# A change to a kernel

A Trainium2 kernel in raw Bass for eight cores. Each change is traced through the code before it is run; then its result is given, and at the end why.

## The inputs

The reference program's inputs, by name, type and shape, before any split over the cores:

~~~text
L0_attn_x: float32 [16, 1024, 256]
L0_attn_W_ret: float32 [256, 256]
L0_attn_b_ret: float32 [256]
L0_attn_ln1_scale: float32 [256]
L0_attn_ln1_bias: float32 [256]
L0_attn_W1: float32 [256, 1024]
L0_attn_b1: float32 [1024]
L0_attn_W2: float32 [1024, 256]
L0_attn_b2: float32 [256]
L0_attn_ln2_scale: float32 [256]
L0_attn_ln2_bias: float32 [256]
L0_ffn_W_fc: float32 [1024, 256]
L0_ffn_ln_w: float32 [1024]
L0_ffn_ln_b: float32 [1024]
L0_ffn_W_proj: float32 [256, 1024]
~~~

## The kernel

This version passes the check below. Parts that the changes do not touch are left out, as marked.

~~~python
from contextlib import ExitStack
import concourse.bass as bass
from concourse import mybir
F32 = mybir.dt.float32
F16 = mybir.dt.float16
U32 = mybir.dt.uint32
ALU = mybir.AluOpType
ACT = mybir.ActivationFunctionType
AX_X = mybir.AxisListType.X
P = 128
H = 256
F = 1024
KC = H // P
FC = F // P
TILES = 4
# ... lines 16 to 22 left out
NORM_SCALE = 2.0 ** 10
PART_SCALE = 2.0 ** 14
GATE_SCALE = 2.0 ** 6
EPS = 1e-5
COLUMNS, _next = {}, 0
for _name, _width in (("b_ret", KC), ("s1", KC), ("bias1", KC), ("b1", FC), ("ln_w", FC), ("ln_b", FC)):
    COLUMNS[_name] = (_next, _next + _width)
    _next += _width
N_COLUMNS = _next
# ... lines 32 to 46 stand in the diff
VARIANCE_AT, CENTRE_AT, OUT_AT = 1, 2, {2: (3, 4), 3: (3, 5)}
OUT_FIRST_AT = (1, 2)
PARTS_AT = 5
def preln_retention_ffn_ternary_kernel(nc, x, W_ret, W1, W2, W_fcT, W_projT, columns, b_rows, out):
# ... lines 51 to 58 left out
    with ExitStack() as ctx:
        def sb(name, shape, dt=F32):
            return ctx.enter_context(nc.sbuf_tensor(name, shape, dt))
        def sem(name):
            return ctx.enter_context(nc.semaphore(name))
        wret_hi, wret_lo = sb("wret_hi", [P, KC, H], F16), sb("wret_lo", [P, KC, H], F16)
        w1_hi, w1_lo = sb("w1_hi", [P, KC, F], F16), sb("w1_lo", [P, KC, F], F16)
        w2_hi, w2_lo = sb("w2_hi", [P, FC, H], F16), sb("w2_lo", [P, FC, H], F16)
        qfc = sb("qfc", [P, KC, F], F16)
        qproj = sb("qproj", [P, FC, H], F16)
        wret_raw, w1_raw = sb("wret_raw", [P, KC, H]), sb("w1_raw", [P, KC, F])
        wfc_raw, wproj_raw = sb("wfc_raw", [P, KC, F]), sb("wproj_raw", [P, FC, H])
        cols = sb("cols", [P, N_COLUMNS])
        bret_half, b1_full, gate_col = sb("bret_half", [P, KC]), sb("b1_full", [P, FC]), sb("gate_col", [P, FC])
        rows = sb("rows", [P, len(ROWS), H])
        cs_row, bp_row = sb("cs_row", [P, H]), sb("bp_row", [P, H])
        def column(name):
            return cols[:, slice(*COLUMNS[name])]
        s1_row, hbias_row, b2_row, s2_row, bias2_row = (rows[:, n] for n in range(len(ROWS)))
        ident, ones = sb("ident", [P, P]), sb("ones", [P, P])
        halves = sb("halves", [P, TOK])
# ... lines 80 to 86 stand in the diff
        sq_sum, sq_all = sb("sq_sum", [P, 8]), sb("sq_all", [P, 8])
        root, pow2, ipow2, part_inv = (sb(n, [P, 8]) for n in ("root", "pow2", "ipow2", "part_inv"))
        w1_inv, w1s_total = sb("w1_inv", [P, KC]), sb("w1s_total", [P, 1])
        ret_scale, w1_scale, w2_scale, gate_back, lnb_back = (
            sb(n, [P, 1]) for n in ("ret_scale", "w1_scale", "w2_scale", "gate_back", "lnb_back"))
        lnb_scaled, rest = sb("lnb_scaled", [P, FC]), sb("rest", [P, 2 * FC])
# ... lines 93 to 106 left out
        scratch = [work[:, 4 * n:4 * n + 4].rearrange("p c n -> p (c n)") for n in range(2)]
        g_sum = [work[:, 2 * n:2 * n + 2] for n in range(2)]
        x0_of = [x0, z, x0, x0]
        x1_of = [x1[:, 0], x1[:, 1], wproj_raw[:, 0:TILES], w1_raw[:, 0].rearrange("p (t n) -> p t n", n=H)]
        x2T_second = w1_raw[:, 1].bitcast(F16).rearrange("p (h c n) -> p h c n", h=2, n=TOK)
# ... lines 112 to 114 left out
        w1_product = y[:].rearrange("p s t n -> p s (t n)")
        w2_junk = g2T_hi[:].rearrange("p c n -> p (c n)").bitcast(F32)
        VARIANCE = {"x": (NORM_SCALE ** -2, EPS * NORM_SCALE ** -2), "h": (NORM_SCALE ** -2, EPS),
                    "z": (1.0, EPS), "1": (NORM_SCALE ** -2, EPS * NORM_SCALE ** -2)}
        parts = wret_raw[:].rearrange("p c n -> p (c n)").bitcast(F16).rearrange("p (c m) -> p c m", m=P)
        part_rows = w1_raw[:, 0, 0:H]
        pick_cs, pick_bp = w1_raw[:, 0, H:H + P], w1_raw[:, 0, H + P:2 * H]
        LN = ("x", "h", "z", "1")
        bn = {n: sb(f"bn_{n}", [P, TILES, 6]) for n in LN}
        mv = {n: sb(f"mv_{n}", [P, TILES, 2]) for n in LN}
        var_eps = {n: sb(f"var_eps_{n}", [P, TILES]) for n in LN + ("g",)}
        neg_mean = {n: sb(f"neg_mean_{n}", [P, TILES]) for n in LN}
# ... lines 127 to 131 left out
        front = [ctx.enter_context(nc.psum_tensor(f"front{j}", [P, HALF], F32)) for j in range(2)]
# ... lines 133 to 136 left out
        def ring_banks(first):
            return [ring[first][:], ring[first + 1][:]]
        def transposed_to(last_x2=False):
            return [bank[:].rearrange("p t d -> p (t d)") for bank in acc] if last_x2 else [bank[:] for bank in front]
        def totals_of(b, n):
            return (acc[n][:, 0] if b == LAST - 1 else front[n])[:, 0:TILES]
        b1_sums, w2_sums, abs_sums_all = acc[1][:, 0, 0:FC], acc[1][:, 0, FC:FC + 3], acc[0][:, 0, 0:2]
        loaded = {n: sem(f"loaded_{n}") for n in ("W_ret", "W1", "W2", "W_fc", "W_proj", "cols", "rows")}
        constants = sem("constants")
        sums_ret, sums_w1, sums_w2, sums_abs = (sem(n) for n in ("sums_ret", "sums_w1", "sums_w2", "sums_abs"))
        squares_w1 = sem("squares_w1")
        totals_ret, totals_w1, totals_w2, totals_abs = (
            sem(n) for n in ("totals_ret", "totals_w1", "totals_w2", "totals_abs"))
        dve_setup = sem("dve_setup")
        ret_scaled, w1_scaled, w2_scaled = sem("ret_scaled"), sem("w1_scaled"), sem("w2_scaled")
# ... lines 152 to 158 stand in the diff
        parts_zeroed, parts_ready, picks_ready = sem("parts_zeroed"), sem("parts_ready"), sem("picks_ready")
        part_sums, parts_copied, part_totals, ternary_rows_ready = (
            sem(n) for n in ("part_sums", "parts_copied", "part_totals", "ternary_rows_ready"))
        x_first = [sem("x_first0"), sem("x_first1")]
        x_loaded, y_stored = [sem("x_loaded0"), sem("x_loaded1")], [sem("y_stored0"), sem("y_stored1")]
        bn_done = {n: sem(f"bn_done_{n}") for n in LN}
        st_ready = {n: sem(f"st_ready_{n}") for n in LN}
        eps_added = {n: sem(f"eps_added_{n}") for n in LN + ("g",)}
        rs_done = {n: sem(f"rs_done_{n}") for n in LN + ("g",)}
        x0_ready, xbias_ready = sem("x0_ready"), sem("xbias_ready")
        x0_transposed, x0_hi, x0_lo = sem("x0_transposed"), sem("x0_hi"), sem("x0_lo")
        gates_ready, tanh_ready, scan_ready = sem("gates_ready"), sem("tanh_ready"), sem("scan_ready")
        ret_back, hs_ready = sem("ret_back"), sem("hs_ready")
        xhat_ready, hmul_done, hres_ready = sem("xhat_ready"), sem("hmul_done"), sem("hres_ready")
        xh_transposed, xh_hi, xh_lo = sem("xh_transposed"), sem("xh_hi"), sem("xh_lo")
        up1, gelu1, g1_hi, g1_lo = sem("up1"), sem("gelu1"), sem("g1_hi"), sem("g1_lo")
        down1, z_ready = sem("down1"), sem("z_ready")
        zn_done, zmul_done, z_shifted, x1_ready = (sem(n) for n in ("zn_done", "zmul_done", "z_shifted", "x1_ready"))
        x2_ready, x1b_ready, gback_ready = sem("x2_ready"), sem("x1b_ready"), sem("gback_ready")
        x2_transposed, x2_hi, x2_lo = sem("x2_transposed"), sem("x2_hi"), sem("x2_lo")
        up2, gelu2 = sem("up2"), sem("gelu2")
        g2_hi, g2_lo, squared = sem("g2_hi"), sem("g2_lo"), sem("squared")
        g_started, g_added, sq_added = sem("g_started"), sem("g_added"), sem("sq_added")
        g_totals, sq_totals, g_means, g_diff = (
            sem(n) for n in ("g_totals", "sq_totals", "g_means", "g_diff"))
        down2, centred, y_ready = sem("down2"), sem("centred"), sem("y_ready")
        x0_first = sem("x0_first")
# ... lines 186 to 198 left out
        def statx_at(k):
            return {0: STATX0_AT, 1: STATX1_AT}.get(k, STATX_AT)
# ... lines 201 to 211 left out
        def _(sp):
# ... lines 213 to 216 left out
            def weight(dst, src, name):
                sp.dma_start(dst, src.rearrange("(c p) d -> p c d", p=P)).then_inc(loaded[name], 16)
            for j in range(2):
                sp.dma_start(x_in[:, 0, 2 * j:2 * j + 2], tokens(x_flat, 0, 2 * j, 2)).then_inc(x_first[j], 16)
            weight(wret_raw[:], W_ret, "W_ret")
            weight(w1_raw[:], W1, "W1")
            load(1)
            weight(w2_raw, W2, "W2")
# ... lines 225 to 231 stand in the diff
                    load(k + 3)
                if runs(k - 2):
                    b = k - 2
                    step = store_tiles(b)
# ... lines 236 to 242 left out
        def _(pool):
            pool.memset(warm[:], 1.0).then_inc(constants, 1)
            pool.memset(ones[:], 1.0).then_inc(constants, 1)
            pool.memset(ident[:], 0.0).then_inc(constants, 1)
            pool.wait_ge(constants, 3)
            pool.affine_select(out=ident[:], in_=ident[:], compare_op=ALU.not_equal, fill=1.0,
                               base=0, pattern=[[-1, P]], channel_multiplier=1).then_inc(constants, 1)
# ... lines 250 to 265 stand in the diff
            def normalise(dst, src, n, done, first=0):
                for t in range(first, TILES):
                    last = pool.tensor_scalar(dst[:, t], src[:, t], neg_mean[n][:, t:t + 1],
                                              rstd[n][:, t:t + 1], ALU.add, ALU.mult)
# ... lines 270 to 287 stand in the diff
                    .then_inc(gback_ready, 1)
            def add_bias(b):
                pool.tensor_tensor(x_bias[:, b % 2], x_in[:, b % 2], over_tiles(bias2_row), ALU.add)\
                    .then_inc(xbias_ready, 1)
            def add_square(b, c):
# ... lines 293 to 296 left out
                pool.tensor_tensor(total, total, square[:, square_home(b, c)], ALU.add).then_inc(sq_added, 1)
# ... lines 298 to 300 left out
            def residual(b):
                pool.wait_ge(xhat_ready, nth(b, 1, 1))
                pool.tensor_tensor(h_res[:, b % 2], xhat[:], over_tiles(s1_row), ALU.mult).then_inc(hmul_done, 1)
                pool.wait_ge(hmul_done, nth(b, 1, 1))
                pool.tensor_tensor(h_res[:, b % 2], h_res[:, b % 2], over_tiles(hbias_row), ALU.add)\
                    .then_inc(hres_ready, 1)
            def x2_out(b):
                inverse_root("1", b)
                normalise(x2, x1_of[b], "1", x2_ready)
            def add_row(b):
# ... lines 311 to 313 left out
                pool.tensor_tensor(x1_of[b], x1_of[b], over_tiles(bp_row), ALU.add).then_inc(x1b_ready, 1)
            def pick_rows():
                pool.wait_ge(b1_ready, 1)
# ... lines 317 to 325 left out
            def z_to_x1(k):
                pool.wait_ge(zmul_done, k)
                pool.tensor_tensor(x1_of[k], x1_of[k], x_bias[:, k % 2], ALU.add).then_inc(x1_ready, 1)
# ... lines 329 to 363 left out
            def second_layers():
# ... lines 365 to 376 left out
                for c in range(1, squares_added(LAST) + 1):
                    add_square(LAST, c)
                    if c == 1:
                        gate_roots(2)
# ... lines 381 to 397 stand in the diff
            first_layers()
            second_layers()
        @block.scalar
        def _(act):
            act.dma_start(cols[:], columns).then_inc(loaded["cols"], 16)
            act.wait_ge(constants, 2)
            act.activation(warm_act[:], ones[:, 0:1], ACT.Gelu_apprx_tanh)
            def high_parts(b, dst, transposed, done, banks=transposed_to()):
                for m in range(KC):
                    act.wait_ge(transposed, nth(b, KC, m + 1))
                    act.activation(dst[:, m], banks[m], ACT.Copy).then_inc(done, 1)
            def gates_tanh(b):
                for m in range(KC):
# ... lines 411 to 420 stand in the diff
                raw = (wfc_raw, wproj_raw)[n]
                chunks = raw.shape[1] // 2
                flat = raw[:, half * chunks:(half + 1) * chunks].rearrange("p c d -> p (c d)")
                dst = scratch[n][:, half * F:(half + 1) * F]
                act.activation(dst, flat, ACT.Sign, bias=nthr[:, n:n + 1], scale=-1.0).then_inc(signs_done, 1)
                act.wait_ge(signs_done, 2 * n + half + 1)
                act.activation(dst, dst, ACT.Relu).then_inc(below_done[n], 1)
            def w2_high(half):
                cut = slice(half * FC // 2, (half + 1) * FC // 2)
                act.activation(w2_hi[:, cut], w2_raw[:, cut], ACT.Copy, scale=part_inv[:, S_W2:S_W2 + 1])\
                    .then_inc(w2_hi_done, 1)
            def gelu_second(b, c):
                g = ring[c % NG]
                act.wait_ge(up2, nth(b, FC, c + 1))
                act.activation(g[:], g[:], ACT.Gelu, scale=1.0 / NORM_SCALE).then_inc(gelu2, 1)
            def squares(b, c):
                if c == 0:
                    dst = g_sum[b % 2][:, 1]
                    if b >= 2:
                        act.wait_ge(sq_totals, nth(b - 2, 1, 1))
                else:
                    dst = square[:, square_home(b, c)]
                    if nth(b, FC - 1, c) > SQ:
                        act.wait_ge(sq_added, nth(b, FC - 1, c) - SQ)
                act.activation(dst, ring[c % NG][:], ACT.Square).then_inc(squared, 1)
# ... lines 446 to 449 left out
            def gelu_and_high(k, c):
# ... lines 451 to 455 left out
                act.activation(g1T_hi[:, c], g[:], ACT.Copy, scale=part_inv[:, S_GELU:S_GELU + 1])\
                    .then_inc(g1_hi, 1)
            def step(k):
                for c in range(FC):
# ... lines 460 to 465 left out
                    if k == 0 and c == TANH_SECOND_AT:
                        gates_tanh(k + 1)
                    if k == 0 and c in BELOW_AT:
                        below(*BELOW_AT[c])
# ... lines 470 to 473 left out
                for c in range(FC):
                    if k == 1:
                        second(k - 1, c)
                    if c == (XHAT_AT if k == 1 else 0) and runs(k + 1):
# ... lines 478 to 483 stand in the diff
                squares(b, c)
                if c == 0:
                    start_sum(b)
            def second_layers():
# ... lines 488 to 492 left out
            act.wait_ge(loaded["W_ret"], 16)
            act.activation(square[:, 0], wret_raw[:].rearrange("p c n -> p (c n)"), ACT.Square,
                           accum_out=sq_sum[:, S_RET:S_RET + 1]).then_inc(sums_ret, 1)
# ... lines 496 to 499 left out
            act.wait_ge(loaded["W1"], 16)
            for kc in range(KC):
                act.activation(w1_junk[:, kc], w1_raw[:, kc], ACT.Square, accum_out=w1_sq[:, kc:kc + 1])\
# ... lines 503 to 505 left out
            act.wait_ge(loaded["W2"], 16)
            act.activation(w2_junk, w2_raw.rearrange("p c n -> p (c n)"), ACT.Square,
                           accum_out=sq_sum[:, S_W2:S_W2 + 1]).then_inc(sums_w2, 1)
            high_parts(1, x0T_hi, x0_transposed, x0_hi, ring_banks(0))
            act.wait_ge(w1_scaled, 2)
# ... lines 511 to 521 stand in the diff
            second_layers()
        @block.vector
        def _(dve):
            count = [0]
            def go(instruction):
                count[0] += 1
                instruction.then_inc(dve_setup, 1)
            def settle():
                dve.wait_ge(dve_setup, count[0])
            def link(instruction):
                go(instruction)
                settle()
            def small_columns():
                dve.wait_ge(loaded["cols"], 16)
                for n, name in enumerate(("b1", "bias1", "ln_w", "ln_b")):
                    go(dve.tensor_reduce(out=small[:, n:n + 1], in_=column(name), axis=AX_X, op=ALU.max,
                                         apply_absolute_value=True))
                go(dve.tensor_tensor(s1_sq[:], column("s1"), column("s1"), ALU.mult))
                link(dve.tensor_scalar(bret_half[:], column("b_ret"), 0.5, None, ALU.mult))
                go(dve.tensor_tensor(sq_sum[:, S_B1:S_BIAS1 + 1], small[:, 0:2], small[:, 0:2], ALU.mult))
                link(dve.tensor_tensor(sq_sum[:, S_LNW:S_LNB + 1], small[:, 2:4], small[:, 2:4], ALU.mult))
            def power_roots(n, squares):
                link(dve.tensor_scalar(sq_all[:, n], squares, 2.0 ** -120, 4.0, ALU.max, ALU.mult))
                link(dve.tensor_scalar(root[:, n].bitcast(U32), sq_all[:, n].bitcast(U32), 1, 0x7F800000,
                                       ALU.logical_shift_right, ALU.bitwise_and))
                link(dve.reciprocal(ipow2[:, n], root[:, n]))
            def powers(n, done, value):
                dve.tensor_scalar(part_inv[:, n], ipow2[:, n], PART_SCALE * 2.0 ** -64, None, ALU.mult)\
                    .then_inc(done, 1)
                link(dve.tensor_scalar(pow2[:, n], root[:, n], 2.0 ** 64, None, ALU.mult))
                dve.wait_ge(done, value)
            def retention_scale():
                dve.wait_ge(totals_ret, 1)
                power_roots(slice(S_RET, S_RET + 1), ring[0][:, 0:1])
                powers(slice(S_RET, S_RET + 1), ret_scaled, 1)
                dve.tensor_scalar(ret_scale[:], pow2[:, S_RET:S_RET + 1], 0.5 / (NORM_SCALE * PART_SCALE), None,
                                  ALU.mult).then_inc(ret_scaled, 1)
            def retention_low():
                dve.wait_ge(wret_hi_done, 1)
                dve.scalar_tensor_tensor(wret_lo[:], wret_raw[:], part_inv[:, S_RET:S_RET + 1], wret_hi[:],
                                         ALU.mult, ALU.subtract).then_inc(wret_lo_done, 1)
            def w1_squares():
                dve.wait_ge(sums_w1, KC)
                link(dve.tensor_tensor(w1s_sq[:], w1_sq[:], s1_sq[:], ALU.mult))
                for n, src in ((S_W1, w1s_sq), (S_W1_RAW, w1_sq)):
                    dve.tensor_reduce(out=sq_sum[:, n:n + 1], in_=src[:], axis=AX_X, op=ALU.add)\
                        .then_inc(squares_w1, 1)
            def w1_root():
                dve.wait_ge(totals_w1, 1)
                power_roots(slice(S_W1, S_W1 + 1), ring[2][:, 0:1])
            def w1_scales():
                powers(slice(S_W1, S_W1 + 1), w1_scaled, 1)
                dve.tensor_scalar(w1_inv[:], column("s1"), part_inv[:, S_W1:S_W1 + 1], None, ALU.mult)\
                    .then_inc(w1_scaled, 1)
                link(dve.tensor_scalar(w1_scale[:], pow2[:, S_W1:S_W1 + 1], 1.0 / (NORM_SCALE * PART_SCALE), None,
                                       ALU.mult))
            def hidden_sums():
                go(dve.tensor_copy(sq_all[:, S_W1_RAW:S_BIAS1 + 1], ring[2][:, 1:4]))
                go(dve.tensor_copy(w1s_total[:], ring[2][:, 0:1]))
            def hidden_scales():
                dve.wait_ge(totals_w2, 1)
                gelu_sq = sq_all[:, S_GELU:S_GELU + 1]
                settle()
                go(dve.tensor_copy(sq_all[:, S_W2:S_LNB + 1], w2_sums))
                link(dve.tensor_tensor(gelu_sq, gelu_sq, sq_all[:, S_BIAS1:S_BIAS1 + 1], ALU.mult))
                link(dve.tensor_scalar(gelu_sq, gelu_sq, float(KC), sq_all[:, S_B1:S_B1 + 1], ALU.mult, ALU.add))
                link(dve.scalar_tensor_tensor(gelu_sq, w1s_total[:], float(H), gelu_sq, ALU.mult, ALU.add))
                power_roots(slice(S_GELU, S_LNB + 1), sq_all[:, S_GELU:S_LNB + 1])
                powers(slice(S_GELU, S_LNB + 1), w2_scaled, 1)
                dve.wait_ge(b1_products, 1)
                dve.tensor_tensor(b1_full[:], b1_sums, column("b1"), ALU.add).then_inc(b1_ready, 1)
            def thresholds():
                dve.wait_ge(totals_abs, 1)
                dve.tensor_scalar(thr[:], abs_sums_all, 0.5 / (H * F), 0.5e-6, ALU.mult, ALU.add)\
# ... lines 596 to 619 stand in the diff
                flat, flat_dst = (t[:, cut].rearrange("p c d -> p (c d)") for t in (raw, dst))
                dve.wait_ge(below_done[n], half + 1)
# ... lines 622 to 629 stand in the diff
                settle()
                for src, at, left in sources:
                    go(dve.tensor_tensor(left, src[:], parts[:, :, at], ALU.subtract))
                settle()
                for _, at, left in sources:
                    go(dve.tensor_copy(parts[:, :, at + 1], left))
                settle()
                for _, at, left in sources:
                    dve.tensor_tensor(parts[:, :, at + 2], left, parts[:, :, at + 1], ALU.subtract)\
                        .then_inc(parts_ready, 1)
            def copy_parts():
                dve.wait_ge(part_sums, 1)
                dve.tensor_copy(part_rows, front[0][:, 0:H]).then_inc(parts_copied, 1)
            def ternary_rows():
                dve.wait_ge(part_totals, 1)
# ... lines 645 to 652 stand in the diff
                for t in range(TILES):
                    last = dve.bn_aggr(mv[n][:, t], bn[n][:, t])
                last.then_inc(st_ready[n], 1)
            def moments(n, src):
                for t in range(TILES):
                    last = dve.bn_stats(bn[n][:, t], src[:, t])
                last.then_inc(bn_done[n], 1)
# ... lines 660 to 669 left out
            def normalise(b, dst, src, n, done, tiles=TILES):
                dve.wait_ge(rs_done[n], nth(b, 1, 1))
                for t in range(tiles):
                    last = dve.tensor_scalar(dst[:, t], src[:, t], mv[n][:, t, 0:1],
                                             rstd[n][:, t:t + 1], ALU.subtract, ALU.mult)
                last.then_inc(done, 1)
            def low_parts(b, dst_hi, dst_lo, hi_done, lo_done, banks=transposed_to()):
                for m in range(KC):
                    dve.wait_ge(hi_done, nth(b, KC, m + 1))
                    dve.tensor_tensor(dst_lo[:, m], banks[m], dst_hi[:, m], ALU.subtract).then_inc(lo_done, 1)
            def scan(b, chunks=range(KC)):
                for m in chunks:
                    dve.wait_ge(tanh_ready, nth(b, KC, m + 1))
                    dve.tensor_tensor_scan(ret[:, b % 2, m], halves[:], front[m][:],
                                           -2.0 if b % 2 == 0 else ret[:, 0, m, TOK - 1:TOK],
                                           ALU.mult, ALU.add).then_inc(scan_ready, 1)
            def residual_in(b):
                for j in range(2):
                    dve.wait_ge(ret_back, nth(b, 2, j + 1))
                    dve.scalar_tensor_tensor(hs[:, 2 * j:2 * j + 2].rearrange("p t d -> p (t d)"),
                                             front[j][:], NORM_SCALE / 4,
                                             x0_of[b][:, 2 * j:2 * j + 2].rearrange("p t d -> p (t d)"),
                                             ALU.mult, ALU.add).then_inc(hs_ready, 1)
                dve.wait_ge(hs_ready, nth(b, 2, 2))
                statistics("h", b, hs)
            def gate_means(b):
                dve.wait_ge(g_totals, nth(b, 1, 1))
                total = totals_of(b, 0)
                dve.tensor_scalar(neg_mean_g[:], total, -1.0 / F, None, ALU.mult).then_inc(g_means, 1)
# ... lines 699 to 706 left out
            def centre(b):
                dve.wait_ge(g_means, nth(b, 2, 2))
                dve.wait_ge(down2, nth(b, 1, 1))
                for t in range(TILES):
                    product = acc_of(b)[t // 2][:, t % 2]
                    last = dve.scalar_tensor_tensor(y[:, 0, t] if b == 0 else product, cs_row[:],
                                                    neg_mean_g[:, t:t + 1], product, ALU.mult, ALU.add)
                last.then_inc(centred, 1)
            def finish_out(b, j):
# ... lines 716 to 720 left out
                for t in (2 * j, 2 * j + 1):
                    src = y[:, 0, t] if b == 0 else acc_of(b)[t // 2][:, t % 2]
                    dve.scalar_tensor_tensor(y[:, b % 2, t], src, g_back[:, t:t + 1],
                                             x1_of[b][:, t], ALU.mult, ALU.add).then_inc(y_ready, 1)
            def add_gates(b, c):
# ... lines 726 to 731 left out
                dve.tensor_tensor(total, ring[c % NG][:], total, ALU.add).then_inc(g_added, 1)
            def low_gates(b, c):
# ... lines 734 to 737 left out
                dve.scalar_tensor_tensor(g2T_lo[:, c], ring[c % NG][:], gate_col[:, c:c + 1],
                                         g2T_hi[:, c], ALU.mult, ALU.subtract).then_inc(g2_lo, 1)
# ... lines 740 to 752 left out
            def first_normalised(k):
                x1_k = x1_of[k]
                dve.wait_ge(st_ready["z"], nth(k, 1, 1))
                for t in range(TILES):
                    last = dve.scalar_tensor_tensor(x1_k[:, t], z[:, t], mv["z"][:, t, 0:1], s2_row,
                                                    ALU.subtract, ALU.mult)
                last.then_inc(z_shifted, 1)
# ... lines 760 to 762 left out
                for t in range(TILES):
                    last = dve.scalar_tensor_tensor(x1_k[:, t], x1_k[:, t], rstd["z"][:, t:t + 1],
                                                    x_bias[:, k % 2, t], ALU.mult, ALU.add)
                last.then_inc(x1_ready, 1)
# ... lines 767 to 793 left out
            def step(k):
# ... lines 795 to 798 left out
                for c in range(FC):
                    if runs(k):
                        dve.wait_ge(g1_hi, nth(k, FC, c + 1))
                        dve.scalar_tensor_tensor(g1T_lo[:, c], ring[c % NG][:], part_inv[:, S_GELU:S_GELU + 1],
                                                 g1T_hi[:, c], ALU.mult, ALU.subtract).then_inc(g1_lo, 1)
# ... lines 804 to 844 left out
            for j in range(2):
                dve.wait_ge(x_first[j], 16)
                for t in (2 * j, 2 * j + 1):
                    last = dve.bn_stats(bn["x"][:, t], x_in[:, 0, t])
            last.then_inc(bn_done["x"], 1)
# ... lines 850 to 857 left out
            scan(0)
            w1_root()
            w1_scales()
            residual_in(0)
# ... lines 862 to 867 stand in the diff
            for k in range(BLOCKS):
                step(k)
            second_layers()
        @block.tensor
        def _(pe):
# ... lines 873 to 875 left out
            def transposes(src, done, banks=transposed_to()):
                for m in range(KC):
                    for t in range(TILES):
                        last = pe.transpose(banks[m][:, t * P:(t + 1) * P], src[:, t, m * P:(m + 1) * P], ident[:])
                    last.then_inc(done, 1)
            def over_partitions(dst, src, done):
                pe.matmul(dst, ones[:], src, start=True, stop=True).then_inc(done, 1)
            def bias_products(c0, c1):
                for c in range(c0, c1):
                    for kc in range(KC):
                        last = pe.matmul(b1_sums[:, c:c + 1], w1_raw[:, kc, c * P:(c + 1) * P],
                                         column("bias1")[:, kc:kc + 1], start=(kc == 0), stop=(kc == KC - 1))
                if c1 == FC:
                    last.then_inc(b1_products, 1)
            def products(dst, parts, first=True, last=True, **kw):
                for n, (lhsT, rhs) in enumerate(parts):
                    mm = pe.matmul(dst, lhsT, rhs, start=first and n == 0, stop=last and n == len(parts) - 1, **kw)
                return mm
            def gates(b):
                for m in range(KC):
                    for kc in range(KC):
                        if m == 0:
                            pe.wait_ge(x0_lo, nth(b, KC, kc + 1))
                        mm = products(front[m][:], ((wret_hi[:, kc, m * P:(m + 1) * P], x0T_hi[:, kc]),
                                                    (wret_hi[:, kc, m * P:(m + 1) * P], x0T_lo[:, kc]),
                                                    (wret_lo[:, kc, m * P:(m + 1) * P], x0T_hi[:, kc])),
                                      first=kc == 0, last=kc == KC - 1)
# ... lines 903 to 916 left out
                    pe.wait_ge(g_added, nth(b, FC - 1, c))
                pe.wait_ge(squared, nth(b, FC, c + 1))
                pe.wait_ge(g2_lo, nth(b, FC, c + 1))
            def up_first(k, c):
# ... lines 921 to 928 stand in the diff
                        if k == 0:
                            pe.wait_ge(w1_lo_done, kc + 1)
                    products(ring[c % NG][:], ((w1_hi[:, kc, cols_c], xhT_hi[:, kc]),
                                               (w1_lo[:, kc, cols_c], xhT_hi[:, kc])), first=kc == 0, last=False)
                for kc in range(KC):
                    if c == 0:
                        pe.wait_ge(xh_lo, nth(k, KC, kc + 1))
                    mm = products(ring[c % NG][:], ((w1_hi[:, kc, cols_c], xhT_lo[:, kc]),),
                                  first=False, last=kc == KC - 1)
                mm.then_inc(up1, 1)
            def down_first(k, c):
                pe.wait_ge(g1_lo, nth(k, FC, c + 1))
                for t in range(TILES):
                    toks = slice(t * P, (t + 1) * P)
                    mm = products(acc[t // 2][:, t % 2], ((g1T_hi[:, c, toks], w2_hi[:, c]),
                                                          (g1T_hi[:, c, toks], w2_lo[:, c]),
                                                          (g1T_lo[:, c, toks], w2_hi[:, c])),
                                  first=c == 0 and t % 2 == 0, last=c == FC - 1, skip_group_check=True)
                    if c == FC - 1 and t % 2:
                        mm.then_inc(down1, 1)
            def up_second(b, c):
# ... lines 950 to 953 left out
                if b == 0 and c == 0:
                    pe.wait_ge(ternary_done, 4)
                products(ring[c % NG][:], [
                    (qfc[:, kc, c * P:(c + 1) * P], part[:, kc])
                    for kc in range(KC) for part in x2T[b % 2]]).then_inc(up2, 1)
            def totals(b, n):
# ... lines 960 to 967 left out
                for t in range(TILES):
                    for j, part in enumerate(parts_of):
                        last = pe.matmul(totals_of(b, n)[:, t:t + 1], part[:, t * P:(t + 1) * P], ones[:, 0:1],
                                         start=(j == 0), stop=(j == len(parts_of) - 1))
                last.then_inc((g_totals, sq_totals)[n], 1)
            def down_second(b, c):
                pe.wait_ge(g2_lo, nth(b, FC, c + 1))
                for t in range(TILES):
                    toks = slice(t * P, (t + 1) * P)
                    mm = products(acc_of(b)[t // 2][:, t % 2], ((g2T_hi[:, c, toks], qproj[:, c]),
                                                          (g2T_lo[:, c, toks], qproj[:, c])),
                                  first=c == 0 and t % 2 == 0, last=c == FC - 1, skip_group_check=True)
                if c == FC - 1:
                    mm.then_inc(down2, 1)
            def part_products():
                pe.wait_ge(xh_lo, nth(2, KC, KC))
                pe.wait_ge(parts_ready, 2)
                for c in range(FC):
                    last = pe.matmul(front[0][:, 0:H], parts[:, c], qproj[:, c], start=(c == 0), stop=(c == FC - 1))
                last.then_inc(part_sums, 1)
# ... lines 988 to 992 left out
                    .then_inc(part_totals, 1)
            def starts_early(k):
                return k == 2
            def step(k):
# ... lines 997 to 1005 stand in the diff
                        if k == 0 and c == LAG:
                            pe.wait_ge(b1_ready, 1)
                            pe.wait_ge(abs_read, 1)
                        if k == 0 and (c - LAG) % (FC // 2) == 0:
# ... lines 1010 to 1028 left out
                    if k == 0 and c == FC + LAG - 1:
                        pe.wait_ge(xhat_ready, nth(1, 1, 1))
                        transposes(xhat, xh_transposed)
                    if k == 2 and c == FC + LAG - 2:
                        pe.wait_ge(x2_lo, nth(1, KC, KC))
                        pe.wait_ge(xhat_ready, nth(3, 1, 1))
# ... lines 1035 to 1041 left out
                if k == 1:
                    for c in range(early(k), FC + LAG2):
# ... lines 1044 to 1052 left out
                        if c == XHAT_AT:
                            pe.wait_ge(xhat_ready, nth(k + 1, 1, 1))
# ... lines 1055 to 1094 left out
            over_partitions(ring[0][:, 0:1], sq_sum[:, S_RET:S_RET + 1], totals_ret)
# ... lines 1096 to 1100 left out
            pe.wait_ge(wret_lo_done, 1)
            gates(0)
            pe.wait_ge(squares_w1, 2)
            over_partitions(ring[2][:, 0:4], sq_sum[:, S_W1:S_BIAS1 + 1], totals_w1)
            pe.wait_ge(loaded["W1"], 16)
            pe.wait_ge(loaded["cols"], 16)
            bias_products(0, BIAS_FIRST)
# ... lines 1108 to 1123 stand in the diff
CORES = 8
AS_THEY_ARE = ("L0_attn_W_ret", "L0_attn_W1", "L0_attn_W2")
TRANSPOSED = ("L0_ffn_W_fc", "L0_ffn_W_proj")
AS_COLUMNS = ("L0_attn_b_ret", "L0_attn_ln1_scale", "L0_attn_ln1_bias", "L0_attn_b1", "L0_ffn_ln_w", "L0_ffn_ln_b")
AS_ROWS = ("L0_attn_ln1_scale", "L0_attn_ln1_bias", "L0_attn_b2", "L0_attn_ln2_scale", "L0_attn_ln2_bias")
def kernel(**inputs):
# ... lines 1130 to 1138 left out
    shared["rows"] = np.concatenate([np.asarray(inputs[name]) for name in AS_ROWS])
# ... lines 1140 to 1147 left out
~~~

## The check

Each version is built for the chip and then run in the instruction-level simulator with its race detector on. The run must end, and the outputs must be finite and agree with the reference within bounds. A version can fail by a data race, a semaphore race, a deadlock, NaN or inf, wrong values, a read of memory that it has not written, or a refusal by the build. The simulator fills memory that was never written with NaN and refuses most reads of bytes that still belong to an earlier tile.

## Change 1, to the kernel above

~~~diff
--- before.py
+++ after.py
@@ -32,15 +32,16 @@
 ROWS = ("s1", "bias1", "b2", "s2", "bias2")
 S_RET, S_W1, S_W1_RAW, S_B1, S_BIAS1, S_W2, S_LNW, S_LNB = range(8)
 S_GELU = S_W1_RAW
+W1_FIRST = slice(0, F // 4)
+W1_REST = (slice(F // 4, F // 2), slice(F // 2, F))
 X0T_AT, GATES_AT, STAT1_AT, RET_AT, X2T_AT = 1, 3, 2, 5, 6
 STATX_AT = 2
 XHAT_AT = 2
-TANH_SECOND_AT, SCAN_SECOND_AT, BACK_SECOND_AT, STATX0_AT = 1, 1, 3, 6
-ABS_TOTALS_AT = 1
+TANH_SECOND_AT, SCAN_SECOND_AT, BACK_SECOND_AT, STATX0_AT = 1, 1, 3, 7
 X1_FIRST_AT, STAT1_FIRST_AT, STATX1_AT, X2T_FIRST_AT = 1, 2, 7, 7
 STAT1_LATE_AT = 5
 BIAS_FIRST = 2
-BELOW_AT = {2: (0, 0), 3: (0, 1), 5: (1, 0), 6: (1, 1)}
+BELOW_AT = {3: (0, 0), 4: (0, 1), 5: (1, 0), 6: (1, 1)}
 BY_VECTOR = 3
 STATZ_FIRST_AT, STATZ_LAST_AT, STAT1_LAST_AT = 1, 0, 3
 X2T_SECOND_AT = {1: 3, 2: 6}
@@ -80,7 +81,7 @@
         expo = sb("expo", [P, TILES])
         warm = sb("warm", [P, TOK], F16)
         warm_act = sb("warm_act", [P, 1])
-        abs_sum = sb("abs_sum", [P, 2])
+        abs_sum = sb("abs_sum", [P, 3])
         thr, nthr = sb("thr", [P, 2]), sb("nthr", [P, 2])
         small = sb("small", [P, 4])
         s1_sq, w1_sq, w1s_sq = sb("s1_sq", [P, KC]), sb("w1_sq", [P, KC]), sb("w1s_sq", [P, KC])
@@ -152,7 +153,8 @@
         b1_products, b1_ready = sem("b1_products"), sem("b1_ready")
         wret_hi_done, w1_hi_done, w2_hi_done = sem("wret_hi_done"), sem("w1_hi_done"), sem("w2_hi_done")
         wret_lo_done, w1_lo_done, w2_lo_done = sem("wret_lo_done"), sem("w1_lo_done"), sem("w2_lo_done")
-        w1_product_done = sem("w1_product_done")
+        w1_product_done, w1_lo_rest = sem("w1_product_done"), sem("w1_lo_rest")
+        scales_done = sem("scales_done")
         rows_ready, abs_read, ternary_done = sem("rows_ready"), sem("abs_read"), sem("ternary_done")
         nthr_ready, signs_done = sem("nthr_ready"), sem("signs_done")
         below_done = [sem("below_done0"), sem("below_done1")]
@@ -225,7 +227,9 @@
             weight(wfc_raw[:], W_fcT, "W_fc")
             sp.dma_start(rows[:].rearrange("p n d -> p (n d)"), b_rows.partition_broadcast(P))\
                 .then_inc(loaded["rows"], 16)
-            weight(wproj_raw[:], W_projT, "W_proj")
+            for half in range(2):
+                weight(wproj_raw[:, half * FC // 2:(half + 1) * FC // 2],
+                       W_projT[half * F // 2:(half + 1) * F // 2, :], "W_proj")
             for k in range(-1, BLOCKS + 2):
                 if runs(k + 3) and runs(k + 1):
                     sp.wait_ge(xbias_ready, nth(k + 1, 1, 1))
@@ -250,16 +254,17 @@
             pool.memset(expo[:], -0.5).then_inc(constants, 1)
             pool.memset(halves[:], 0.5).then_inc(constants, 1)
             pool.wait_ge(constants, 6)
-            def inverse_root(n, b):
+            def inverse_root(n, b, negated=True):
                 if n == "g":
                     pool.wait_ge(g_diff, nth(b, 1, 1))
                     pool.tensor_scalar(var_eps[n][:], mean_sq[:], EPS, EPS, ALU.add, ALU.max)\
                         .then_inc(eps_added[n], 1)
                 else:
                     pool.wait_ge(st_ready[n], nth(b, 1, 1))
-                    pool.tensor_scalar(var_eps[n][:], mv[n][:, :, 1], *VARIANCE[n], ALU.mult, ALU.add)
-                    pool.tensor_scalar(neg_mean[n][:], mv[n][:, :, 0], -1.0, None, ALU.mult)\
-                        .then_inc(eps_added[n], 1)
+                    last = pool.tensor_scalar(var_eps[n][:], mv[n][:, :, 1], *VARIANCE[n], ALU.mult, ALU.add)
+                    if negated:
+                        last = pool.tensor_scalar(neg_mean[n][:], mv[n][:, :, 0], -1.0, None, ALU.mult)
+                    last.then_inc(eps_added[n], 1)
                 pool.wait_ge(eps_added[n], nth(b, 1, 1))
                 pool.tensor_tensor(rstd[n][:], var_eps[n][:], expo[:], ALU.pow).then_inc(rs_done[n], 1)
                 pool.wait_ge(rs_done[n], nth(b, 1, 1))
@@ -270,18 +275,32 @@
                 last.then_inc(done, 1)
             def over_tiles(row):
                 return row[:, None, :].to_broadcast([P, TILES, H])
-            def w1_scaled_half(half):
-                cut = slice(half * F // 2, (half + 1) * F // 2)
-                for kc in range(KC):
-                    pool.tensor_scalar(w1_product[:, kc, cut], w1_raw[:, kc, cut], w1_inv[:, kc:kc + 1], None,
-                                       ALU.mult).then_inc(w1_product_done, 1)
-            def w1_low(half):
-                cut = slice(half * F // 2, (half + 1) * F // 2)
-                pool.wait_ge(w1_product_done, KC * (half + 1))
+            def w1_scaled_part(part, kc):
+                pool.tensor_scalar(w1_product[:, kc, W1_REST[part]], w1_raw[:, kc, W1_REST[part]],
+                                   w1_inv[:, kc:kc + 1], None, ALU.mult).then_inc(w1_product_done, 1)
+            def w1_low(part):
+                cut = W1_REST[part]
+                pool.wait_ge(w1_product_done, KC * (part + 1))
                 for kc in range(KC):
                     pool.wait_ge(w1_hi_done, kc + 1)
                     pool.tensor_tensor(w1_lo[:, kc, cut], w1_product[:, kc, cut], w1_hi[:, kc, cut], ALU.subtract)\
-                        .then_inc(w1_lo_done, 1)
+                        .then_inc(w1_lo_rest, 1)
+            def output_scales():
+                pool.wait_ge(b1_ready, 1)
+                pool.wait_ge(loaded["cols"], 16)
+                pool.tensor_scalar(w2_scale[:], pow2[:, S_W2:S_W2 + 1], pow2[:, S_GELU:S_GELU + 1],
+                                   PART_SCALE ** -2, ALU.mult, ALU.mult).then_inc(scales_done, 1)
+                pool.tensor_scalar(gate_back[:], pow2[:, S_LNW:S_LNW + 1], 1.0 / GATE_SCALE, None, ALU.mult)\
+                    .then_inc(scales_done, 1)
+                pool.tensor_scalar(lnb_back[:], pow2[:, S_LNB:S_LNB + 1], 1.0 / GATE_SCALE, None, ALU.mult)\
+                    .then_inc(scales_done, 1)
+                for dst, name, at in ((gate_col, "ln_w", S_LNW), (lnb_scaled, "ln_b", S_LNB)):
+                    pool.tensor_scalar(dst[:], column(name), ipow2[:, at:at + 1], GATE_SCALE * 2.0 ** -64,
+                                       ALU.mult, ALU.mult).then_inc(scales_done, 1)
+            def bias_rows():
+                pool.wait_ge(loaded["rows"], 16)
+                pool.tensor_scalar(s1_row, s1_row, 1.0 / NORM_SCALE, None, ALU.mult).then_inc(rows_ready, 1)
+                pool.tensor_tensor(hbias_row, hbias_row, b2_row, ALU.add).then_inc(rows_ready, 1)
             def gate_roots(b):
                 inverse_root("g", b)
                 pool.tensor_scalar(g_back[:], rstd["g"][:], gate_back[:, 0:1], None, ALU.mult)\
@@ -381,17 +400,21 @@
                 gate_roots(LAST)
             inverse_root("x", 0)
             normalise(x0, x_in[:, 0], "x", x0_ready, BY_VECTOR)
+            pool.wait_ge(wret_lo_done, 1)
+            pool.memset(parts, 0.0).then_inc(parts_zeroed, 1)
             next_x(1)
             pool.wait_ge(w1_scaled, 2)
             pool.wait_ge(sums_w1, KC)
-            w1_scaled_half(0)
-            inverse_root("h", 0)
-            pool.wait_ge(xhat_ready, 1)
+            for kc in range(KC):
+                w1_scaled_part(0, kc)
+            w1_scaled_part(1, 0)
+            inverse_root("h", 0, negated=False)
+            pool.wait_ge(b1_ready, 1)
             w1_low(0)
-            w1_scaled_half(1)
+            w1_scaled_part(1, 1)
             w1_low(1)
-            pool.wait_ge(ternary_done, 2)
-            pool.wait_ge(loaded["rows"], 16)
+            output_scales()
+            bias_rows()
             add_bias(0)
             pool.wait_ge(rows_ready, 2)
             residual(0)
@@ -411,10 +434,15 @@
                     act.wait_ge(gates_ready, nth(b, KC, m + 1))
                     act.activation(front[m][:], front[m][:], ACT.Tanh, bias=bret_half[:, m:m + 1],
                                    scale=ret_scale[:, 0:1]).then_inc(tanh_ready, 1)
-            def abs_sums(n):
-                act.wait_ge(loaded[("W_fc", "W_proj")[n]], 16)
-                act.activation(scratch[n], (wfc_raw, wproj_raw)[n][:].rearrange("p c d -> p (c d)"), ACT.Abs,
-                               accum_out=abs_sum[:, n:n + 1]).then_inc(sums_abs, 1)
+            def abs_sums():
+                act.wait_ge(loaded["W_fc"], 16)
+                act.activation(scratch[0], wfc_raw[:].rearrange("p c d -> p (c d)"), ACT.Abs,
+                               accum_out=abs_sum[:, 0:1]).then_inc(sums_abs, 1)
+                for half in range(2):
+                    act.wait_ge(loaded["W_proj"], 16 * (half + 1))
+                    act.activation(scratch[1][:, half * F:(half + 1) * F],
+                                   wproj_raw[:, half * FC // 2:(half + 1) * FC // 2].rearrange("p c d -> p (c d)"),
+                                   ACT.Abs, accum_out=abs_sum[:, 1 + half:2 + half]).then_inc(sums_abs, 1)
             def below(n, half):
                 if (n, half) == (0, 0):
                     act.wait_ge(nthr_ready, 1)
@@ -478,6 +506,8 @@
                         high_parts(k + 1, xhT_hi, xh_transposed, xh_hi)
             def second(b, c):
                 gelu_second(b, c)
+                if b == 0 and c == 0:
+                    act.wait_ge(scales_done, 5)
                 act.wait_ge(gelu2, nth(b, FC, c + 1))
                 act.activation(g2T_hi[:, c], ring[c % NG][:], ACT.Copy, scale=gate_col[:, c:c + 1])\
                     .then_inc(g2_hi, 1)
@@ -511,11 +541,10 @@
             for kc in range(KC):
                 act.activation(w1_hi[:, kc], w1_raw[:, kc], ACT.Copy, scale=w1_inv[:, kc:kc + 1])\
                     .then_inc(w1_hi_done, 1)
-            abs_sums(0)
+            abs_sums()
             high_parts(0, xhT_hi, xh_transposed, xh_hi, ring_banks(2))
             act.wait_ge(w2_scaled, 1)
             w2_high(0)
-            abs_sums(1)
             act.wait_ge(b1_ready, 1)
             for k in range(BLOCKS):
                 step(k)
@@ -596,24 +625,16 @@
                     .then_inc(abs_read, 1)
                 dve.wait_ge(abs_read, 1)
                 dve.tensor_scalar(nthr[:], thr[:], -1.0, None, ALU.mult).then_inc(nthr_ready, 1)
-            def w2_scales():
-                go(dve.tensor_scalar(gate_back[:], pow2[:, S_LNW:S_LNW + 1], 1.0 / GATE_SCALE, None, ALU.mult))
-                go(dve.tensor_scalar(lnb_back[:], pow2[:, S_LNB:S_LNB + 1], 1.0 / GATE_SCALE, None, ALU.mult))
-                go(dve.tensor_scalar(gate_col[:], column("ln_w"), ipow2[:, S_LNW:S_LNW + 1],
-                                     GATE_SCALE * 2.0 ** -64, ALU.mult, ALU.mult))
-                go(dve.tensor_scalar(lnb_scaled[:], column("ln_b"), ipow2[:, S_LNB:S_LNB + 1],
-                                     GATE_SCALE * 2.0 ** -64, ALU.mult, ALU.mult))
-                link(dve.tensor_scalar(w2_scale[:], pow2[:, S_W2:S_W2 + 1], pow2[:, S_GELU:S_GELU + 1],
-                                       PART_SCALE ** -2, ALU.mult, ALU.mult))
+            def w1_low():
+                for kc in range(KC):
+                    dve.wait_ge(w1_hi_done, kc + 1)
+                    dve.scalar_tensor_tensor(w1_lo[:, kc, W1_FIRST], w1_raw[:, kc, W1_FIRST], w1_inv[:, kc:kc + 1],
+                                             w1_hi[:, kc, W1_FIRST], ALU.mult, ALU.subtract).then_inc(w1_lo_done, 1)
             def w2_low(half):
                 dve.wait_ge(w2_hi_done, half + 1)
                 cut = slice(half * FC // 2, (half + 1) * FC // 2)
                 dve.scalar_tensor_tensor(w2_lo[:, cut], w2_raw[:, cut], part_inv[:, S_W2:S_W2 + 1], w2_hi[:, cut],
                                          ALU.mult, ALU.subtract).then_inc(w2_lo_done, 1)
-            def bias_rows():
-                dve.wait_ge(loaded["rows"], 16)
-                dve.tensor_scalar(s1_row, s1_row, 1.0 / NORM_SCALE, None, ALU.mult).then_inc(rows_ready, 1)
-                dve.tensor_tensor(hbias_row, hbias_row, b2_row, ALU.add).then_inc(rows_ready, 1)
             def ternary(n, half):
                 raw, dst = ((wfc_raw, qfc), (wproj_raw, qproj))[n]
                 cut = slice(half * raw.shape[1] // 2, (half + 1) * raw.shape[1] // 2)
@@ -622,8 +643,8 @@
                 dve.scalar_tensor_tensor(flat_dst, flat, thr[:, n:n + 1], scratch[n][:, half * F:(half + 1) * F],
                                          ALU.is_gt, ALU.subtract).then_inc(ternary_done, 1)
             def three_parts():
-                dve.memset(parts, 0.0).then_inc(parts_zeroed, 1)
                 dve.wait_ge(parts_zeroed, 1)
+                dve.wait_ge(scales_done, 5)
                 sources = [(src, n * P // 2, rest[:, n * FC:(n + 1) * FC]) for n, src in enumerate((gate_col, lnb_scaled))]
                 for src, at, _ in sources:
                     go(dve.tensor_copy(parts[:, :, at], src[:]))
@@ -645,8 +666,8 @@
                 dve.tensor_copy(cs_row[:], front[1][:, 0:H]).then_inc(ternary_rows_ready, 1)
                 dve.tensor_scalar(bp_row[:], front[1][:, H:2 * H], lnb_back[:, 0:1], None, ALU.mult)\
                     .then_inc(ternary_rows_ready, 1)
-            setup_parts = {(0, 0): [thresholds, w2_scales, lambda: w2_low(1), bias_rows], (0, 1): [three_parts],
-                           (0, 2): [lambda: ternary(0, 0)], (0, 3): [lambda: ternary(0, 1)],
+            setup_parts = {(0, 0): [thresholds], (0, 2): [lambda: w2_low(1)], (0, 4): [three_parts],
+                           (0, 5): [lambda: ternary(0, 0)], (0, 6): [lambda: ternary(0, 1)],
                            (1, 4): [lambda: ternary(1, 0)], (1, 6): [lambda: ternary(1, 1)]}
             def aggregate(n, b):
                 dve.wait_ge(bn_done[n], nth(b, 1, 1))
@@ -862,6 +883,7 @@
             low_parts(1, x0T_hi, x0T_lo, x0_hi, x0_lo, ring_banks(0))
             hidden_sums()
             normalise(0, xhat, hs, "h", xhat_ready)
+            w1_low()
             hidden_scales()
             low_parts(0, xhT_hi, xhT_lo, xh_hi, xh_lo, ring_banks(2))
             w2_low(0)
@@ -921,8 +943,9 @@
                 cols_c = slice(c * P, (c + 1) * P)
                 if c < NG and k == 2:
                     gates_read(k - 2, c + NG)
-                if k == 0 and c == FC // 2:
-                    pe.wait_ge(w1_lo_done, 2 * KC)
+                for part in range(2):
+                    if k == 0 and c == W1_REST[part].start // P:
+                        pe.wait_ge(w1_lo_rest, KC * (part + 1))
                 for kc in range(KC):
                     if c == 0:
                         pe.wait_ge(xh_hi, nth(k, KC, kc + 1))
@@ -997,9 +1020,6 @@
                 for c in range(FC + LAG):
                     if c < FC and runs(k) and not (c < EARLY1 and starts_early(k)):
                         up_first(k, c)
-                    if k == 0 and c == ABS_TOTALS_AT:
-                        pe.wait_ge(sums_abs, 2)
-                        over_partitions(abs_sums_all, abs_sum[:], totals_abs)
                     if c >= LAG and runs(k):
                         if c == LAG and k == 2:
                             pe.wait_ge(centred, nth(k - 2, 1, 1))
@@ -1108,16 +1128,20 @@
             retention_back(0)
             pe.wait_ge(x0_ready, 2)
             transposes(x0_of[1], x0_transposed, ring_banks(0))
+            pe.wait_ge(sums_w2, 1)
+            over_partitions(w2_sums, sq_sum[:, S_W2:S_LNB + 1], totals_w2)
             for c in range(BIAS_FIRST, FC, 3):
                 keep_warm(WARM_RET)
                 bias_products(c, c + 3)
-            pe.wait_ge(sums_w2, 1)
-            over_partitions(w2_sums, sq_sum[:, S_W2:S_LNB + 1], totals_w2)
             keep_warm(WARM_SUMS)
             gates(1)
             pe.wait_ge(xhat_ready, 1)
             transposes(xhat, xh_transposed, ring_banks(2))
             keep_warm(WARM_XHAT)
+            pe.wait_ge(sums_abs, 3)
+            pe.matmul(abs_sums_all[:, 0:1], ones[:], abs_sum[:, 0:1], start=True, stop=True)
+            pe.matmul(abs_sums_all[:, 1:2], ones[:], abs_sum[:, 1:2], start=True, stop=False)
+            pe.matmul(abs_sums_all[:, 1:2], ones[:], abs_sum[:, 2:3], start=False, stop=True).then_inc(totals_abs, 1)
             for k in range(BLOCKS):
                 step(k)
             second_layers()
~~~

### Trace

1. Hunks in the diff's order.
- Constants: adds `W1_FIRST` = columns 0:256 and `W1_REST` = 256:512 and 512:1024; drops `ABS_TOTALS_AT`; moves `STATX0_AT` and `BELOW_AT`.
- `abs_sum` grows to [P, 3].
- New semaphores `w1_lo_rest` and `scales_done`.
- SP: `W_proj` load becomes two DMAs, both on `loaded["W_proj"]`.
- Pool: `negated` flag; W1 parts; `output_scales`; `bias_rows`; zeroing of `parts`; a new order.
- ACT: `abs_sums` has three activations; `scales_done` wait in `second`; `abs_sums(1)` moved ahead of `w2_high(0)`.
- DVE: `w1_low` on the first quarter; `w2_scales` and `bias_rows` removed; `three_parts` waits instead of clearing; `setup_parts` and the prologue change.
- PE: waits on `w1_lo_rest`; abs totals move before the steps, as three matmuls; `w2_sums` total moves before the later bias products.

2. `W_proj` load. SP runs `for half in range(2): weight(wproj_raw[:, half * FC // 2:(half + 1) * FC // 2], ...)`. With FC = 8 these fill chunks 0:4 and 4:8 from rows 0:512 and 512:1024. The shapes agree: [128, 4, 256] on each side. Each DMA adds 16 to `loaded["W_proj"]`, and SP has no wait between the two. Both can therefore be in flight.

3. Consumers of that semaphore: `act.wait_ge(loaded["W_proj"], 16 * (half + 1))`. For half 0 the value is 16, for half 1 it is 32. Can 16 be reached without the first DMA finished? The Trainium skill, in its page on DMA, says that the participating engines finish independently, each adding one, and that two DMAs in flight on one semaphore let the later DMA's early increments fill the count for the earlier. For example, 12 increments from the first and 4 from the second give 16 while four engines' shares of chunks 0:4 are unlanded. The next ACT instruction reads exactly `wproj_raw[:, 0:4]`. Is anything else ordering it? ACT has waited on `loaded["W_fc"]`, an earlier DMA, which says nothing of this one. The suspicion stands: different increments can meet the wait for 16. The wait for 32 is sound, since 32 is the full sum. By contrast the x block 0 halves use separate `x_first[0]` and `x_first[1]`.

4. W1 low part. Pool increments `w1_product_done` in the order part 0 kc 0, part 0 kc 1, part 1 kc 0, part 1 kc 1. `w1_low(0)` waits 2 and `w1_low(1)` waits 4, issued after the fourth. DVE writes `W1_FIRST` and adds 1 to `w1_lo_done` per kc; PE at c = 0 waits 1, then 2. At c = 256/128 = 2 PE waits `w1_lo_rest` 2, at c = 4 it waits 4. All columns are covered, and each semaphore has one incrementing engine. This is sound.

5. Could Pool's `pool.wait_ge(b1_ready, 1)` before `w1_low(0)` block? `b1_ready` comes from DVE's `hidden_scales`, which needs `totals_w2` and `b1_products`. PE issues both before its `xhat_ready` wait. DVE's `normalise(0, xhat, ...)` needs `rs_done["h"]`, which Pool gives before that wait. DVE `w1_low` needs `w1_hi_done` from ACT, which needs `w1_scaled` 2. No cycle appears.

6. Zeroing `parts`, an alias of `wret_raw`. Pool waits `wret_lo_done`; DVE's low part itself waited on `wret_hi_done`, and ACT's square precedes that on a FIFO queue. The readers are finished. `dve.wait_ge(parts_zeroed, 1)` orders the later writes.

7. Scales. Pool's five `scales_done` increments cover `w2_scale`, `gate_back`, `lnb_back`, `gate_col` and `lnb_scaled`. ACT waits 5 before its first use of `gate_col`; DVE waits 5 in `three_parts` at (0, 4). The powers are linked before `b1_ready`. The scalar operands are SBUF [P, 1], legal on Pool. The DVE line reading `w2_scale` is left out; it consumes finished acc products, which come after c = 4 of step 0.

8. Rows. DVE lost its own `loaded["rows"]` wait while `first_normalised` reads `s2_row`. Pool waits `rows_ready` 2 before `residual(0)`, whose `hres_ready` precedes z and its statistics. The line where DVE waits on it is left out, but the chain closes if h_res is waited for at all.
`inverse_root("h", 0, negated=False)` leaves `neg_mean["h"]` unwritten; DVE normalises "h" with `mv`, so nothing printed reads it.

9. Abs totals. ACT makes three `sums_abs` increments and PE waits 3. Column 0 is one group; column 1 starts, clearing bits of the bank, then accumulates the third matmul. Column 0 is already closed, so its data stays. PE overwrites acc[0] only after `abs_read`. The waits inside ACT's `abs_sums` are for loads alone, and what ACT waits for ahead of them, up to `w1_scaled` 2, comes from PE and DVE work before PE's wait for `sums_abs`, so no cycle forms. The other users of `scratch[1]` are `below` and `ternary`, both in printed lines.

10. `w2_sums` is `acc[1][:, 0, 8:11]` and `b1_sums` is `acc[1][:, 0, 0:8]`, one bank. PE now does `over_partitions(w2_sums, ...)`, then `bias_products(2, 5)` and `(5, 8)` into that bank. DVE does `dve.wait_ge(totals_w2, 1)` and then `go(dve.tensor_copy(sq_all[:, S_W2:S_LNB + 1], w2_sums))`. Its `b1_products` wait comes only later. Does an earlier DVE wait cover the bias products? `x0_hi`, `rs_done["h"]` and `w1_hi_done` stem from work before them. So a bank conflict is possible: PE writing columns 2..7 while DVE reads 8..10. Columns differ, and DVE first has xhat normalisation and two W1 low instructions to do, so overlap in time is unlikely; a check by bank ordering would still object. Values are otherwise fine: no group is open when the start flag clears the bank.

11. `setup_parts`: thresholds at c = 0, `below` on ACT at c = 3..6, ternary(0, ·) on DVE at 5 and 6, so `below_done` comes from earlier ACT work. `w2_low(1)` at c = 2 feeds the second half of down products, whose wait is in lines left out.

12. Weighing. Step 3 is structural: the wait for 16 is shared by two unordered DMAs on every schedule. Step 10 is a second fault, a bank conflict with disjoint columns that depends on timing or on the detector's granularity. The forecast is a semaphore race on `loaded["W_proj"]`, with the acc[1] conflict as the alternative.

Verdict before the run: it fails with a semaphore race (chance of passing: 13 in 100).

### Result

The version failed with a semaphore race.

~~~text
SemaphoreRace: Activation (I-459) waits for semaphore $104 loaded_W_proj >= 16, which can be met by SP (I-60) (incremented it to 16) and also by SP (I-61) (incremented it to 32): on hardware the wait may pass after either.
~~~

## Trying a fix

Step 3 found it: SP (I-60) and SP (I-61), the two `W_proj` DMAs, share $104, so Activation (I-459) may pass 16 on mixed increments. Each half needs its own semaphore. Step 10's acc[1] conflict is mended too, by waiting for `b1_products` before DVE reads `w2_sums`.

~~~diff
--- before.py
+++ after.py
@@ -143,5 +143,5 @@
             return (acc[n][:, 0] if b == LAST - 1 else front[n])[:, 0:TILES]
         b1_sums, w2_sums, abs_sums_all = acc[1][:, 0, 0:FC], acc[1][:, 0, FC:FC + 3], acc[0][:, 0, 0:2]
-        loaded = {n: sem(f"loaded_{n}") for n in ("W_ret", "W1", "W2", "W_fc", "W_proj", "cols", "rows")}
+        loaded = {n: sem(f"loaded_{n}") for n in ("W_ret", "W1", "W2", "W_fc", "W_proj", "W_proj_rest", "cols", "rows")}
         constants = sem("constants")
         sums_ret, sums_w1, sums_w2, sums_abs = (sem(n) for n in ("sums_ret", "sums_w1", "sums_w2", "sums_abs"))
@@ -230,5 +230,5 @@
             for half in range(2):
                 weight(wproj_raw[:, half * FC // 2:(half + 1) * FC // 2],
-                       W_projT[half * F // 2:(half + 1) * F // 2, :], "W_proj")
+                       W_projT[half * F // 2:(half + 1) * F // 2, :], ("W_proj", "W_proj_rest")[half])
             for k in range(-1, BLOCKS + 2):
                 if runs(k + 3) and runs(k + 1):
@@ -440,5 +440,5 @@
                                accum_out=abs_sum[:, 0:1]).then_inc(sums_abs, 1)
                 for half in range(2):
-                    act.wait_ge(loaded["W_proj"], 16 * (half + 1))
+                    act.wait_ge(loaded[("W_proj", "W_proj_rest")[half]], 16)
                     act.activation(scratch[1][:, half * F:(half + 1) * F],
                                    wproj_raw[:, half * FC // 2:(half + 1) * FC // 2].rearrange("p c d -> p (c d)"),
@@ -610,4 +610,5 @@
             def hidden_scales():
                 dve.wait_ge(totals_w2, 1)
+                dve.wait_ge(b1_products, 1)
                 gelu_sq = sq_all[:, S_GELU:S_GELU + 1]
                 settle()
@@ -618,5 +619,4 @@
                 power_roots(slice(S_GELU, S_LNB + 1), sq_all[:, S_GELU:S_LNB + 1])
                 powers(slice(S_GELU, S_LNB + 1), w2_scaled, 1)
-                dve.wait_ge(b1_products, 1)
                 dve.tensor_tensor(b1_full[:], b1_sums, column("b1"), ALU.add).then_inc(b1_ready, 1)
             def thresholds():
~~~

Each `W_proj` half now has one DMA on its own semaphore, and 16 is that DMA's full sum. ACT still waits for both before the third `sums_abs` increment. The moved `b1_products` wait closes no cycle, since PE issues the bias products before its `xhat_ready` wait. One more semaphore should fit. The remaining risk is a race hidden behind the first, likely over a buffer whose users are left out. Chance of passing: 77 in 100.

The patched version passed the check.

The run confirms that the patched version passes; it was not run on a chip. The patch cures the race: 16 on either semaphore is now one DMA's full sum, and the split load stays. The moved `b1_products` wait orders the PSUM bank too, but gives up overlap of DVE's scale arithmetic with the later bias products. No run tested that hunk alone, so the pass does not prove that the check needed it.

## Why change 1 failed

The rule comes from the Trainium skill's page on DMA bandwidth and descriptors: of two DMAs in flight on one semaphore, only the full sum says that all the data has landed, so a wait for one of them needs a semaphore of its own.

In the starting kernel a single DMA added 16 to `loaded["W_proj"]`, so 16 meant all landed. With the change, ACT on a chip could sum stale bytes into `abs_sum[:, 1:2]`, which would give a wrong threshold (not run).

The trace in hindsight. The forecast before the first run was right, and step 3 decided it.

Step 10's second doubt is not in the message. The starting kernel issued the `w2_sums` total after the last bias products, so `totals_w2` ordered DVE's read behind them; the change took that order away. The patched version restores it with the earlier `dve.wait_ge(b1_products, 1)`. Whether the check would have reported that conflict is not run, and step 10's "unlikely" overlap was a guess at timing.

Steps 7, 8 and 11 leaned partly on left-out lines: the reader of `w2_scale`, the wait on `hres_ready`, and the PE wait for the second half of `w2_lo`. The patched version leaves those parts unchanged and passes, which settles them for the check.

To carry over. When one DMA is split into several that are in flight together, check each wait on their shared semaphore: only the full sum is a safe threshold, and a wait for one part needs its own semaphore.
